# A change to a kernel

A Trainium2 kernel in raw Bass. Each change is traced through the code before it is run; then its result is given, and at the end why.

## The inputs

From the reference program:

~~~python
kernel_name = 'mk_adaln_attn_ffn_d1_seqx_r8_0d0b8c'
~~~

The reference program's inputs, by name, type and shape:

~~~text
x: float32 [64, 32, 512]
itok_B_0_15: int32 [64]
condB_codebook: float32 [64]
L0_cond_weights: float32 [16, 32, 32]
L0_attn_Wq: float32 [512, 4096]
L0_attn_bq: float32 [4096]
L0_attn_Wk: float32 [512, 4096]
L0_attn_bk: float32 [4096]
L0_attn_Wv: float32 [512, 4096]
L0_attn_bv: float32 [4096]
L0_attn_Wo: float32 [4096, 512]
L0_attn_bo: float32 [512]
L0_attn_gq: float32 [4096]
L0_attn_gk: float32 [4096]
L0_cond2_weight: float32 [512, 512]
L0_cond2_scale_log: float32 [512, 4, 1]
L0_cond2_lora_A: float32 [64, 512]
L0_cond2_lora_B: float32 [512, 64]
L0_ffn_A: float32 [8, 16, 512]
L0_ffn_B: float32 [8, 512, 16]
L0_ffn_Wr: float32 [8, 512]
L0_ffn_br: float32 [8]
~~~

## The kernel

This version passes the check below. Parts that the changes do not touch are left out, as marked.

~~~python
from contextlib import ExitStack
import concourse.bass as bass
from concourse import mybir
F32 = mybir.dt.float32
F32R = mybir.dt.float32r
I32 = mybir.dt.int32
ALU = mybir.AluOpType
ACT = mybir.ActivationFunctionType
AX = mybir.AxisListType.X
P = 128
B, C, D = 64, 32, 512
KI = D // P
TOK = B * C
HALF = TOK // 2
NT = TOK // P
NB = P // C
NCH = 4
TC = NT // NCH
CH = TC * P
H = 32
DH = 128
INNER = H * DH
S16 = 16
NP = H // 2
EPS = 1e-6
SCORE_SCALE = 1.0 / DH ** 0.5
G = 4
RANK = 64
LORA_SCALE = 32.0 / RANK
NCODE = 64
E_ = 8
R_ = 16
LR = E_ * R_ + E_
OUT_SCALE = E_ * (32.0 / R_)
BIG = 3.0e38
MAGIC = 12582912.0
LOG2E = 1.4426950408889634
LN2_HI, LN2_LO = 0.693359375, -2.12194440e-4
TAYLOR = [1 / 5040, 1 / 720, 1 / 120, 1 / 24, 1 / 6, 1 / 2, 1.0]
N_QK = 2 * H
N_V = 32
N_ST = N_QK + N_V
QUADS = 8
STEPS = NCH * NP
NG = STEPS // 4
WA = {1: 0, 2: 256, 6: 1024, 5: 1280, 7: 2048, 3: 2560}
WA_LO = {1: 512, 2: 512, 6: 512, 5: 512, 7: 256, 3: 256, 4: 256}
WV = {1: 0, 2: 3072, 5: 1536, 6: 4608, 7: 2560, 4: 5120, 3: 6144}
WV_LO = {1: 512, 2: 1024, 5: 2048, 6: 3584, 7: 4096, 4: 5632, 3: 6656}
def wa_cols(j, h):
    return (3072 + 512 * (h % 2)) if j == 4 else WA[j]
def levels_qk(s):
    return 0 if s < 5 or s > 58 else 2 if s > 6 and s % 6 == 1 else 1
def levels_v(s):
    u = s - N_QK
    if u < 5 or u >= 28:
        return {3: 1, 4: 2, 28: 1}.get(u, 0)
    return 3 if u in (23, 27) else (3, 2, 3, 2)[u % 4]
def build(nc, x_nat, x_tr, cond_w, cond_idx, codebook, wqk, wv_in, wo_in, vecs, bo, w2, scale_log,
          lora_a, lora_bt, awr, bmat, br, out_t):
    spill = nc.dram_tensor("score_spill", (H, P, NT * C), F32, kind="Internal").ap()
    v_spill = nc.dram_tensor("v_spill", (NP, NT, P, 2 * DH), F32, kind="Internal").ap()
    with ExitStack() as ctx:
        def sb(name, shape, dt=F32):
            return ctx.enter_context(nc.sbuf_tensor(name, shape, dt))
        def sem(name):
            return ctx.enter_context(nc.semaphore(name))
        vec = sb("vec", [P, H, 5])
        ident = sb("ident", [P, P])
        ones = sb("ones", [P, C])
        rqk = sb("rqk", [P, NT * C])
        br_sb = sb("br_sb", [P, E_])
        bo_sb = sb("bo_sb", [P, KI])
        cb = sb("cb", [P, NCODE])
        cbmax = sb("cbmax", [P, 2])
        thr = sb("thr", [P, NCODE + 1])
        thr_t = sb("thr_t", [P, NCODE])
        step = sb("step", [P, NCODE])
        sl = sb("sl", [P, KI * G])
        ek = sb("ek", [P, KI * G])
        er = sb("er", [P, KI * G])
        ep = sb("ep", [P, KI * G])
        e2i = sb("e2i", [P, KI * G], I32)
        gscale = sb("gscale", [P, KI * G])
        grec = sb("grec", [P, KI * G])
        idx_i = sb("idx_i", [S16, B], I32)
        row_i = sb("row_i", [S16, 1], I32)
        qv1n = sb("qv1n", [P, NT])
        qn = sb("qn", [P, NT])
        qn2 = sb("qn2", [P, NT])
        mx = sb("mx", [P, C])
# ... lines 92 to 94 left out
        snap = sb("snap", [P, 4, 512])
        qreg = sb("qreg", [P, 4096])
        accr = sb("accr", [P, 4096])
        sqst = sb("sqst", [P, 5, 512])
        with ExitStack() as mem_a:
            xs_hi = mem_a.enter_context(nc.sbuf_tensor("xs_hi", [P, 7, 2, HALF], F32R))
            xs_lo = mem_a.enter_context(nc.sbuf_tensor("xs_lo", [P, 7, 2, HALF], F32R))
            with ExitStack() as mem_qk:
                wa = mem_qk.enter_context(nc.sbuf_tensor("wa", [P, 4096], F32R))
                qk = mem_qk.enter_context(nc.sbuf_tensor("qk", [P, 4096], F32))
            with ExitStack() as mem_v:
                wv = mem_v.enter_context(nc.sbuf_tensor("wv", [P, 7168], F32R))
                vo = mem_v.enter_context(nc.sbuf_tensor("vo", [P, 2, 512], F32))
        with ExitStack() as mem_b:
            wo_main = mem_b.enter_context(nc.sbuf_tensor("wo_main", [P, 14, 2, 1024], F32R))
            ot = mem_b.enter_context(nc.sbuf_tensor("ot", [P, 2, 2, 2, CH], F32R))
            wo_tail = mem_b.enter_context(nc.sbuf_tensor("wo_tail", [P, 2, 2, 1024], F32R))
        mixw = qreg[:, 0:2048].rearrange("p (t n) -> p t n", t=NT)
        cw = qreg[0:S16, 2048:3072]
        idx_f = qreg[0:S16, 3072:3136]
        onehot = qreg[0:S16, 3136:3200]
        row_f = qreg[0:S16, 3200:3201]
        x_in = {c: t[:, k * 2048:(k + 1) * 2048].rearrange("p (t f) -> p t f", t=TC)
                for c, t, k in ((0, qk, 0), (2, qk, 1), (1, accr, 0), (3, accr, 1))}
        b12 = (sqst[:, 0, :], snap[:, 2, :], sqst[:, 0, :], qk[:, 3584:4096])
        tt = ({j: sqst[:, j, :] for j in (1, 2, 3, 4)},
              {j: qreg[:, 1536 + j * 512:2048 + j * 512] for j in (1, 2, 3, 4)})
        blk = {(name, par): qk[:, (2 * i + par) * 512:(2 * i + par + 1) * 512]
               for i, name in enumerate(("q_lo", "q_hi", "k_lo", "k_hi")) for par in range(2)}
        blk["q_lo", 2] = sqst[:, 3, :]
        acc = accr[:, :].rearrange("p (a n) -> p a n", a=2)
        stage = sqst[:, 4, :]
        a1, a3, a2 = snap[:, 0, :], snap[:, 2, :], (snap[:, 1, :], snap[:, 3, :])
        qv = (qreg[:, 0:1024], accr[:, 0:1024])
        update = (qreg[:, 1024:2048], accr[:, 2048:3072])
        qf = (qreg[:, 2048:3072], accr[:, 1024:2048])
        qm = qreg[:, 3072:4096]
        la = (qreg[0:RANK, 3072:3584], accr[0:RANK, 3072:3584])
        lbt = (qreg[0:RANK, 3584:4096], accr[0:RANK, 3584:4096])
        s_v = qreg[:, 0:2048]
        v_raw = {j: t[:, k * 512:(k + 1) * 512] for j, t, k in
                 ((1, wraw, 0), (2, wraw, 1), (4, wraw, 3), (6, s_v, 0), (5, s_v, 1), (7, s_v, 2), (3, s_v, 3))}
        v_out = {11: vo[:, 0, :], 22: vo[:, 1, :], 21: sqst[:, 0, :], 12: sqst[:, 1, :]}
        kv, kn, kn2 = sqst[:, 2, :], sqst[:, 3, :], sqst[:, 4, :]
        sc = (wraw[:, 0:1024], wraw[:, 1024:2048])
        pt = qreg[:, 0:2048].rearrange("p (a h t n) -> p a h t n", a=2, h=2, t=TC)
        vb_first = qreg[:, 3072:4096].rearrange("p (t n) -> p t n", t=TC)
        vb = [sqst[:, k:k + 2, :].rearrange("p a n -> p (a n)").rearrange("p (t n) -> p t n", t=TC) for k in (2, 0)]
        wo_raw = (accr[:, 3072:4096], accr[:, 2048:3072])
        xr = [accr[:, k:k + 2048].rearrange("p (i n) -> p i n", i=KI) for k in (0, 2048)]
        small = snap[:, :, :].rearrange("p a n -> p (a n)")
        awr_sb = small[:, 0:KI * LR].rearrange("p (i n) -> p i n", i=KI)
        b_sb = small[:, 0:D]
        lowmat = small[:, KI * LR:2 * KI * LR].rearrange("p (i n) -> p i n", i=KI)
        lmx = small[:, 1100:1104]
        lsum = small[:, 1108:1112]
        linv = small[:, 1116:1120]
        lex = small[:, 1124:1156].rearrange("p (t e) -> p t e", t=TC)
        rl = qreg[:, 2048:2048 + TC * LR].rearrange("p (t n) -> p t n", t=TC)
        low_s = qreg[:, 2624:3136].rearrange("p (t n) -> p t n", t=TC)
        low_t = qreg[:, 3136:3648]
        def wo_slot(p):
            return wo_main[:, p] if p < 14 else wo_tail[:, p - 14]
        bank = [ctx.enter_context(nc.psum_tensor(f"bank{i}", [P, 512], F32)) for i in range(8)]
        def bank_a(s):
            return bank[4 - 4 * (s % 2)]
        def bank_b(s):
            return bank[5 - 4 * (s % 2)]
        def bank_c(s):
            return bank[6 - 4 * (s % 2)]
        def values(b):
            return vb_first if b in (1, 3) else vb[b % 2]
        def pv_bank(b, r):
            return bank[4 + 2 * (b % 2) + r]
        def pv_part(b, r, h):
            return pv_bank(b, r)[:, h * 256:(h + 1) * 256].rearrange("p (t n) -> p t n", t=TC)
        def ot_part(o, r):
            return o.rearrange("p (t r n) -> p r t n", t=TC, r=2)[:, r]
        def mix_bank(g, r):
            return bank[4 * (g == 1) + r]
        def mix_block(q, j):
            src = bank[0][q * C:(q + 1) * C, :].rearrange("p (m t j) -> p j t m", m=C // NB, j=NB)[:, j]
            return mixw[j * C:(j + 1) * C, :, j * C + q:(j + 1) * C:NB], src
        ld_cond = sem("ld_cond")
        ld_x = [sem(f"ld_x{c}") for c in range(NCH)]
        ld_vec = sem("ld_vec")
        ld_code = sem("ld_code")
        ld_quant = [sem("ld_quant0"), sem("ld_quant1")]
        ld_awr = sem("ld_awr")
        ld_ffn = sem("ld_ffn")
# ... lines 185 to 193 left out
        mix_zero = sem("mix_zero")
        mix_raw = sem("mix_raw")
        mix_done = sem("mix_done")
        onehot_done = sem("onehot_done")
        vec_ready = sem("vec_ready")
        chain = sem("chain")
        mixed = sem("mixed")
        x_act = sem("x_act")
        x_dve = sem("x_dve")
        t_hi = sem("t_hi")
        t_lo = sem("t_lo")
        p_done = {j: sem(f"p{j}_done") for j in range(1, 8)}
        a1_kept = sem("a1_kept")
        a2_kept = sem("a2_kept")
        a3_kept = sem("a3_kept")
        c11_done = sem("c11_done")
        c12_done = sem("c12_done")
        c21_done = sem("c21_done")
        c22_done = sem("c22_done")
        gq_lo = sem("gq_lo")
        gq_hi = sem("gq_hi")
        sq_ready = sem("sq_ready")
        acc_done = sem("acc_done")
        scored = sem("scored")
        kept = sem("kept")
        spilled = sem("spilled")
        w_hi = {g: sem(f"w{g}_hi") for g in (1, 6, 7, 3, 4)}
        w_lo = {g: sem(f"w{g}_lo") for g in (1, 6, 7, 3, 4)}
        s_added = {g: sem(f"s{g}_added") for g in (1, 2, 3, 4)}
        v_hi = {j: sem(f"v{j}_hi") for j in range(1, 8)}
        v_lo = {j: sem(f"v{j}_lo") for j in range(1, 8)}
        sv_added = {g: sem(f"sv{g}_added") for g in (1, 2, 3, 4)}
        v_stored = {c: sem(f"v_stored{c}") for c in (11, 12, 21, 22)}
        lora_done = sem("lora_done")
        lora_used = sem("lora_used")
        w_eff_done = sem("w_eff_done")
        stat_done = sem("stat_done")
        var_ready = sem("var_ready")
        std_ready = sem("std_ready")
        rqk_ready = sem("rqk_ready")
        pt_zero = sem("pt_zero")
        sm_scaled = sem("sm_scaled")
        sm_shift = sem("sm_shift")
        sm_exp = sem("sm_exp")
        sm_rinv = sem("sm_rinv")
        p_ready = sem("p_ready")
        pt_ready = sem("pt_ready")
        pv_done = sem("pv_done")
        o_hi = sem("o_hi")
        o_lo = sem("o_lo")
        wo_hi = sem("wo_hi")
        wo_lo = sem("wo_lo")
        o_done = sem("o_done")
        o_sum = sem("o_sum")
        res_done = sem("res_done")
        low_raw = sem("low_raw")
        low_ready = sem("low_ready")
        rl_done = sem("rl_done")
        rl_kept = sem("rl_kept")
        logit_shift = sem("logit_shift")
        logit_exp = sem("logit_exp")
        low_scaled = sem("low_scaled")
        lowt_raw = sem("lowt_raw")
        lowt_done = sem("lowt_done")
        fin_raw = sem("fin_raw")
        fin_done = sem("fin_done")
        stored = sem("stored")
        def sq_q_lo(s):
            return 4 * s + 1
        def sq_k_hi(s):
            return 4 * s + 2
        def sq_k_lo(s):
            return 4 * s + 3
        def sq_q_hi(s):
            return 4 * s + 4
        SQ_DIRECT = 8
        N_SQ = 4 * N_QK
        def sq_slot(count):
            return sqst[:, (count - 1 - SQ_DIRECT) % 3, :]
        def acc_of(kind, n):
            return acc[:, kind, n * CH:(n + 1) * CH]
        def quad(s):
            return (s - N_QK) // 4
        block = ctx.enter_context(nc.Block())
        @block.sync
        def _(sp):
            def load_x(c):
                sp.dma_start(x_in[c], x_nat[:, c * TC:(c + 1) * TC, :]).then_inc(ld_x[c], 16)
            sp.dma_start(cw, cond_w).then_inc(ld_cond, 16)
            load_x(0)
            load_x(2)
            sp.dma_start(wraw[:, 0:1024], wqk[0]).then_inc(ld_raw, 16)
            load_x(1)
            load_x(3)
            sp.dma_start(br_sb[:, :], br).then_inc(ld_ffn, 16)
            sp.dma_start(bo_sb[:, :], bo).then_inc(ld_ffn, 16)
            def load_raw(h):
                sp.wait_ge(w_lo[1], h)
                sp.wait_ge(w_lo[4], h)
                sp.wait_ge(s_added[3], h)
                sp.wait_ge(s_added[4], h)
                sp.dma_start(wraw[:, 0:1024], wqk[h]).then_inc(ld_raw, 16)
            load_raw(1)
            sp.wait_ge(mixed, 4 * KI)
            sp.wait_ge(t_lo, 16)
            sp.dma_start(qv[0], w2[:, 0:1024]).then_inc(ld_quant[0], 16)
            sp.dma_start(la[0], lora_a).then_inc(ld_quant[0], 16)
            sp.dma_start(lbt[0], lora_bt).then_inc(ld_quant[0], 16)
            def load_v_raw(g, half):
                if g == 0 and half == 0:
                    sp.wait_ge(w_lo[1], H)
                    sp.wait_ge(w_lo[4], H)
                    sp.wait_ge(s_added[3], H)
                    sp.wait_ge(s_added[4], H)
                elif g == 0:
                    for k in (6, 7, 3):
                        sp.wait_ge(w_lo[k], H)
                elif half == 0:
                    sp.wait_ge(v_lo[1], g)
                    sp.wait_ge(v_lo[2], g)
                    sp.wait_ge(sv_added[4], g)
                else:
                    sp.wait_ge(v_lo[4], g)
                    sp.wait_ge(sv_added[4], g)
                sp.dma_start(wraw[:, half * 1024:(half + 1) * 1024], wv_in[g][:, half * 1024:(half + 1) * 1024])\
                  .then_inc(ld_vraw[half], 16)
            for s in range(1, N_QK):
                if s % 2 == 1 and (s + 3) // 2 < H:
                    load_raw((s + 3) // 2)
                if s == N_QK - 3:
                    load_v_raw(0, 0)
                if s == N_QK - 2:
                    load_v_raw(0, 1)
                if s % 2 == 0:
                    sp.wait_ge(kept, s // 2)
                    sp.dma_start(spill[s // 2 - 1], stage).then_inc(spilled, 16)
            sp.wait_ge(kept, H)
            sp.dma_start(spill[H - 1], stage).then_inc(spilled, 16)
            def store_v(s, c, done):
                u = s - N_QK
                pair, t0 = 2 * (u // 4) + (c // 10 - 1), 8 * (c % 10 - 1) + 2 * (u % 4)
                sp.wait_ge(done, s + 1)
                sp.dma_start(v_spill[pair, t0:t0 + 2].rearrange("t p n -> p t n"),
                             v_out[c].rearrange("p (t n) -> p t n", t=2)).then_inc(v_stored[c], 16)
# ... lines 338 to 344 left out
            def load_v(b):
                if b >= 2:
                    sp.wait_ge(pv_done, b - 1)
                c, p = b // NP, b % NP
                sp.dma_start(values(b), v_spill[p, c * TC:(c + 1) * TC].rearrange("t p n -> p t n"))\
                  .then_inc(ld_v[b % 2], 16)
            def load_wo(p):
                if p >= 2:
                    sp.wait_ge(wo_lo, p - 1)
                sp.dma_start(wo_raw[p % 2], wo_in[p]).then_inc(ld_wo[p % 2], 16)
            for s in range(N_QK, N_ST):
                u = s - N_QK
                if s == N_ST - 5:
                    for j in (1, 2):
                        sp.wait_ge(v_lo[j], QUADS)
                    sp.wait_ge(sv_added[4], QUADS)
                    sp.wait_ge(spilled, 16 * H)
                    load_scores(0)
                if s == N_ST - 4:
                    sp.wait_ge(v_lo[4], QUADS)
                    load_scores(1)
                    sp.wait_ge(rqk_ready, 1)
                    for c in (11, 12, 21, 22):
                        sp.wait_ge(v_stored[c], 16 * 8)
                    load_v(0)
                    load_wo(0)
                if s == N_ST - 2:
                    sp.wait_ge(w_eff_done, 2)
                    load_v(1)
                    load_wo(1)
                if s == N_QK:
                    store_v(s, 11, c11_done)
                store_v(s, 22, c22_done)
                if u == 1:
                    sp.wait_ge(stat_done, 1)
                    sp.dma_start(qv[1], w2[:, 1024:2048]).then_inc(ld_quant[1], 16)
                    sp.dma_start(la[1], lora_a).then_inc(ld_quant[1], 16)
                    sp.dma_start(lbt[1], lora_bt).then_inc(ld_quant[1], 16)
                if s + 1 < N_ST:
                    store_v(s + 1, 11, c11_done)
                else:
                    load_v(2)
                store_v(s, 21, c21_done)
                if s == N_ST - 1:
                    load_v(3)
                    load_wo(2)
                store_v(s, 12, c12_done)
                if u % 4 == 0 and u // 4 + 1 < QUADS:
                    load_v_raw(u // 4 + 1, 0)
                    load_v_raw(u // 4 + 1, 1)
            load_scores(2)
            load_wo(3)
            sp.wait_ge(a1_kept, N_ST)
            sp.wait_ge(c11_done, N_ST)
            sp.wait_ge(c22_done, N_ST)
            sp.wait_ge(c12_done, N_ST)
            sp.dma_start(awr_sb, awr).then_inc(ld_awr, 16)
            def load_res(c):
                if c == 0:
                    sp.wait_ge(low_raw, 2)
                elif c == 1:
                    sp.wait_ge(wo_lo, NP)
                else:
                    sp.wait_ge(stored, 16 * KI * (c - 1))
                sp.dma_start(xr[c % 2], x_tr[:, :, c * CH:(c + 1) * CH]).then_inc(ld_res[c % 2], 16)
            def store_out(c, i):
                sp.wait_ge(fin_done, c * KI + i + 1)
                sp.dma_start(out_t[:, i, c * CH:(c + 1) * CH], xr[c % 2][:, i, :]).then_inc(stored, 16)
            for b in range(2, STEPS, 2):
                c, p = b // NP, b % NP
                if b == 2:
# ... lines 416 to 440 left out
        def _(pe):
            def warm_up(count):
                for _ in range(count):
                    pe.matmul(bank[7][:, 0:P], rqk[:, 0:P], rqk[:, 0:P], start=True, stop=True)
# ... lines 445 to 468 left out
            def lora(ob):
                pe.matmul(bank[7 if ob % 2 else 3][:, :], lbt[ob // 2][:, ob * P:(ob + 1) * P], la[ob // 2],
                          start=True, stop=True).then_inc(lora_done, 1)
            def product(s, j, dst, first):
# ... lines 473 to 496 left out
            def weights_ready(s, j):
                if s < N_QK:
                    if s % 2 == 0 and j != 2 and j != 5:
                        pe.wait_ge(w_lo[j], s // 2 + 1)
                elif s % 4 == 0:
                    pe.wait_ge(v_lo[j], quad(s) + 1)
            def first_weights(s):
                return s < 2 or N_QK <= s < N_QK + 4
            def weights(s, j):
                if first_weights(s):
                    weights_ready(s, j)
            def weights_ahead(s, j):
                s, j = {6: (s, 5), 5: (s + 1, 1), 1: (s - 1, 7), 7: (s + 1, 2), 2: (s - 1, 4), 4: (s, 3), 3: (s + 1, 6)}[j]
                if s < N_ST and not first_weights(s):
                    weights_ready(s, j)
# ... lines 512 to 521 left out
            def p2(s):
                weights(s, 2)
                if s < 2:
                    pe.wait_ge(x_act, 8 * s + 8)
                    pe.wait_ge(x_dve, 14 * s + 13)
                if s >= 2:
                    pe.wait_ge(c11_done, s - 1)
                product(s, 2, bank_c(s), True)
            def p6(s):
                weights(s, 6)
                if s < 2:
                    pe.wait_ge(t_lo, 8 * s + 7)
                pe.wait_ge(a1_kept, s + 1)
                product(s, 6, bank_a(s), False)
            def p5(s):
                weights(s, 5)
                if s < 2:
                    pe.wait_ge(w_lo[6], 1)
                    pe.wait_ge(t_lo, 8 * s + 5)
                if s >= 2:
                    pe.wait_ge(c12_done, s - 1)
                product(s, 5, bank_b(s), True)
            def p7(s):
                weights(s, 7)
                if s < 2:
                    pe.wait_ge(t_lo, 8 * s + 6)
                pe.wait_ge(a2_kept, s + 1)
                product(s, 7, bank_a(s), False)
            def p4(s):
                weights(s, 4)
                if s < 2:
                    pe.wait_ge(t_lo, 8 * s + 8)
                pe.wait_ge(a3_kept, s + 1)
                product(s, 4, bank_a(s), False)
            def p3(s):
                weights(s, 3)
                pe.wait_ge(c22_done, s + 1)
                product(s, 3, bank_b(s), False)
# ... lines 560 to 579 left out
            def norm_sums():
                pe.wait_ge(acc_done, N_SQ - SQ_DIRECT)
                pe.wait_ge(kept, H)
                for t in range(NT):
                    for j in range(NB):
                        cols = slice(t * P + j * C, t * P + (j + 1) * C)
                        pe.matmul(bank[3][j * C:(j + 1) * C, t:t + 1], acc[:, 0, cols], ones[:, 0:1], start=True, stop=True)
                for j in range(NB):
                    keys = acc[:, 1, :].rearrange("p (t n) -> p t n", t=NT)[:, :, j * C:(j + 1) * C]
                    ins = pe.matmul(bank[7][j * C:(j + 1) * C, :].rearrange("p (t k) -> p t k", t=NT), ones[:, 0:C], keys,
                                    start=True, stop=True)
                ins.then_inc(stat_done, 1)
            pe.wait_ge(mix_done, NB * NB)
            mix(0)
            mix(1)
            mix(2)
            p1(0)
            p2(0)
            for s in range(N_QK):
                p6(s)
                p5(s)
                if s == 0:
                    p7(s)
                    mix(3)
                    p4(s)
                    p3(s)
                    p1(s + 1)
                    p2(s + 1)
                    continue
                p1(s + 1)
                p7(s)
                if s % 2 == 0:
                    scores(s // 2 - 1)
                p2(s + 1)
                if s in (3, 4):
                    pe.wait_ge(ld_quant[0], 48)
                    pe.wait_ge(kept, s - 2)
                    lora(s - 3)
                p4(s)
                p3(s)
            def pv(b):
                pe.wait_ge(ld_v[b % 2], 16 * (b // 2 + 1))
                pe.wait_ge(pt_ready, b + 1)
                c, p = b // NP, b % NP
                if b >= 2:
                    pe.wait_ge(o_lo, 2 * b - 2)
                elif b == 0:
                    pe.wait_ge(c21_done, N_ST - 1)
                    pe.wait_ge(c12_done, N_ST - 1)
                else:
                    pe.wait_ge(c11_done, N_ST - 1)
                    pe.wait_ge(lora_used, 4)
                if b == 6:
                    pe.wait_ge(low_ready, 2)
                if c >= 1 and p == 4:
                    pe.wait_ge(rl_kept, 2 * c)
                if c >= 1 and p == 8:
                    pe.wait_ge(lowt_done, c)
                if c >= 1 and p in (10, 12):
                    pe.wait_ge(fin_done, KI * (c - 1) + p - 8)
                for h in range(2):
                    for t in range(TC):
                        for d in range(2):
                            for r in range(2):
                                rows = slice(r * 64, (r + 1) * 64)
                                out = pv_bank(b, r)[d * 64:(d + 1) * 64, (h * TC + t) * 64:(h * TC + t + 1) * 64]
                                ins = pe.matmul(out, values(b)[rows, t, h * DH + d * 64:h * DH + (d + 1) * 64],
                                                pt[rows, b % 2, h, t, r * 64:(r + 1) * 64], start=True, stop=True)
                ins.then_inc(pv_done, 1)
            p5(N_QK)
            p6(N_QK)
            scores(H - 1)
            for s in range(N_QK, N_ST):
                if s > N_QK:
                    p6(s)
                    p5(s)
                if s + 1 < N_ST:
                    p1(s + 1)
                if s == N_QK + 1:
                    norm_sums()
                if s == N_QK + 2:
                    pe.wait_ge(ld_quant[1], 48)
                    pe.wait_ge(var_ready, 2)
                    lora(2)
                    lora(3)
                p7(s)
                if s + 1 < N_ST:
                    p2(s + 1)
                else:
                    pv(0)
                    pv(1)
                p4(s)
                p3(s)
            def project_out(b, outputs=range(KI)):
                c, p = b // NP, b % NP
                if c == 0:
                    pe.wait_ge(wo_lo, p + 1)
                pe.wait_ge(o_lo, 2 * b + 2)
                for i in outputs:
                    if b == 0:
                        pe.wait_ge((c21_done, c12_done, c11_done, lora_used)[i], 4 if i == 3 else N_ST)
                    elif p == 0:
                        pe.wait_ge(res_done, KI * (c - 1) + i + 1)
                    k = 0
                    for h in range(2):
                        col = h * D + i * P
                        for wpart, opart in ((0, 0), (0, 1), (1, 0)):
                            ins = pe.matmul(bank[i][:, :], wo_slot(p)[:, wpart, col:col + P], ot[:, b % 2, opart, h, :],
                                            start=(p == 0 and k == 0), stop=(p == NP - 1 and k == 5))
                            k += 1
                    if p == NP - 1:
                        ins.then_inc(o_sum, 1)
                    elif i == outputs[-1]:
                        ins.then_inc(o_done, 1)
            def low_product(half):
                pe.wait_ge(w_eff_done, 2)
# ... lines 696 to 702 left out
            def job_bank(c, k):
                return bank[(7, 4, 5, 6, 7, 4, 5)[k] if c == NCH - 1 else (4, 5, 4, 4, 5, 4, 5)[k]]
            def low_rank(c, half):
                pe.wait_ge(res_done, KI * (c + 1))
# ... lines 707 to 724 left out
            def transpose_low(c):
                pe.wait_ge(low_scaled, c + 1)
                for t in range(TC):
                    ins = pe.transpose(job_bank(c, 2)[:, t * P:(t + 1) * P], low_s[:, t, :], ident[:, :])
                ins.then_inc(lowt_raw, 1)
            def expert(c, i):
                if i == 0:
                    pe.wait_ge(ld_ffn, 48)
                    pe.wait_ge(lowt_done, c + 1)
                pe.matmul(job_bank(c, 3 + i)[:, :], b_sb[:, i * P:(i + 1) * P], low_t, start=True, stop=True)\
                  .then_inc(fin_raw, 1)
# ... lines 736 to 755 left out
            def hold(count):
                for _ in range(count):
                    pe.matmul(bank[0][:, :], wo_slot(NP - 1)[:, 0, 0:P], ot[:, 1, 0, 0, :], start=True, stop=True)
# ... lines 759 to 766 left out
        def _(act):
# ... lines 768 to 827 left out
            def x_differences(g):
                n, kt = g // 2, g % 2
                cols = slice(n * CH, (n + 1) * CH)
                for j, slot, made in ((1, 5, 2), (3, 7, 4), (2, 6, 5), (4, 4, 7)):
                    act.wait_ge(x_dve, 7 * g + made)
                    act.activation(xs_hi[:, slot - 1, kt, cols], tt[g % 2][j], ACT.Copy).then_inc(t_hi, 1)
# ... lines 834 to 868 left out
            def gain(name, s, ready):
                q = blk[name, s % (3 if name == "q_lo" else 2)]
                act.activation(q, q, ACT.Copy, scale=vec[:, s // 2, 3:4]).then_inc(ready, 1)
            def last_q(s):
                act.wait_ge(c12_done, s + 1)
                square(sq_q_hi(s), 0, s % 2 + 2, blk["q_hi", s % 2], None)
# ... lines 875 to 931 left out
            def exponent(q):
                act.wait_ge(sm_shift, q + 1)
                act.activation(sc[q % 2], sc[q % 2], ACT.Exp).then_inc(sm_exp, 1)
# ... lines 935 to 960 left out
            for s in range(N_QK, N_ST):
# ... lines 962 to 994 left out
                if s == N_ST - 4:
                    for j in (6, 5, 7, 3):
                        act.wait_ge(v_lo[j], QUADS)
                    act.activation(qreg[:, 0:2048], ones[:, 0:1].broadcast_to([P, 2048]), ACT.Copy, scale=0.0)\
                       .then_inc(pt_zero, 1)
                if s == N_ST - 2:
# ... lines 1001 to 1006 left out
            def low_keep(half):
                act.wait_ge(low_raw, half + 1)
                act.activation(lowmat[:, 2 * half:2 * half + 2, :], bank[4 + half][:, 0:2 * LR].rearrange("p (i n) -> p i n", i=2),
                               ACT.Copy).then_inc(low_ready, 1)
            def expert_exp(c):
                act.wait_ge(logit_shift, c + 1)
                act.activation(lex, lex, ACT.Exp).then_inc(logit_exp, 1)
            def keep_lowt(c):
                act.wait_ge(lowt_raw, c + 1)
                if c >= 1:
                    act.wait_ge(fin_raw, KI * c)
                act.activation(low_t, bank[5 if c == NCH - 1 else 4][:, :], ACT.Copy).then_inc(lowt_done, 1)
# ... lines 1019 to 1043 left out
        def _(pool):
# ... lines 1045 to 1072 left out
            def add_v(q, parts=(1, 2)):
                a11, a12, a21, a22 = (wraw[:, i * 512:(i + 1) * 512] for i in range(4))
                s2, s1, s3, s4 = (s_v[:, i * 512:(i + 1) * 512] for i in range(4))
                if 1 in parts:
                    pool.wait_ge(ld_vraw[0], 16 * (q + 1))
                    pool.wait_ge(ld_vraw[1], 16 * (q + 1))
                    if q == 0:
                        pool.wait_ge(w_eff_done, 1)
                    else:
                        for j in (6, 5, 7, 3):
                            pool.wait_ge(v_lo[j], q)
                    pool.tensor_tensor(s1, a21, a22, ALU.add).then_inc(sv_added[1], 1)
                    pool.wait_ge(sv_added[1], q + 1)
                    pool.tensor_tensor(s2, s1, a11, ALU.subtract).then_inc(sv_added[2], 1)
                if 2 in parts:
                    pool.tensor_tensor(s3, a11, a21, ALU.subtract).then_inc(sv_added[3], 1)
                    pool.wait_ge(sv_added[2], q + 1)
                    pool.tensor_tensor(s4, a12, s2, ALU.subtract).then_inc(sv_added[4], 1)
            for k in (1, 2, 3, 4):
                add_qk(k, 0)
            def t_low(g):
                n, kt = g // 2, g % 2
                cols = slice(n * CH, (n + 1) * CH)
                for i, (j, slot) in enumerate(((1, 5), (3, 7), (2, 6), (4, 4))):
                    pool.wait_ge(t_hi, 4 * g + i + 1)
                    pool.tensor_tensor(xs_lo[:, slot - 1, kt, cols], tt[g % 2][j], xs_hi[:, slot - 1, kt, cols].bitcast(F32),
                                       ALU.subtract).then_inc(t_lo, 1)
            def add_square(count, kind, n):
                if count <= SQ_DIRECT:
                    return
                pool.wait_ge(sq_ready, count)
                if count > SQ_DIRECT + 8:
                    pool.wait_ge(acc_done, count - SQ_DIRECT - 8)
                a = acc_of(kind, n)
                pool.tensor_tensor(a, a, sq_slot(count), ALU.add).then_inc(acc_done, 1)
            for g in range(4):
                t_low(g)
            for s in range(N_QK):
                if s >= 1:
                    add_square(sq_q_hi(s - 1), 0, (s - 1) % 2 + 2)
                if s == N_QK - 1:
                    add_v(0, (1,))
                add_square(sq_q_lo(s), 0, s % 2)
                if s == N_QK - 1:
                    add_v(0, (2,))
                if s == 0:
                    add_qk(1, 1)
                    add_qk(2, 1)
                    add_qk(3, 1)
                if s % 2 == 0 and s // 2 + 1 < H:
                    add_qk(4, s // 2 + 1)
                add_square(sq_k_hi(s), 1, s % 2 + 2)
                add_square(sq_k_lo(s), 1, s % 2)
                if s % 2 == 1 and (s + 3) // 2 < H:
                    for k in (1, 2, 3):
                        add_qk(k, (s + 3) // 2)
            add_square(sq_q_hi(N_QK - 1), 0, (N_QK - 1) % 2 + 2)
            def low_v(j, q):
                pool.wait_ge(v_hi[j], q + 1)
                pool.tensor_tensor(wv[:, WV_LO[j]:WV_LO[j] + 512], v_raw[j], wv[:, WV[j]:WV[j] + 512].bitcast(F32),
                                   ALU.subtract).then_inc(v_lo[j], 1)
            def scale_scores(q):
                pool.wait_ge(ld_sc[q % 2], 16 * (q // 2 + 1))
                c = q // 4
                v = sc[q % 2].rearrange("p (h n) -> p h n", h=8)
                keys = rqk[:, c * TC * C:(c + 1) * TC * C].unsqueeze(1).broadcast_to([P, 8, TC * C])
                pool.tensor_tensor(v, v, keys, ALU.mult).then_inc(sm_scaled, 1)
            def normalise(q):
                pool.wait_ge(sm_rinv, q + 1)
                v = sc[q % 2].rearrange("p (m k) -> p m k", k=C)
                pool.tensor_tensor(v, v, rinv[:, :].unsqueeze(2).broadcast_to([P, C, C]), ALU.mult).then_inc(p_ready, 1)
            for q in range(1, QUADS):
                add_v(q)
                for j in (1, 2, 6, 5, 7, 4, 3):
                    low_v(j, q)
            pool.wait_ge(rqk_ready, 1)
            scale_scores(0)
            scale_scores(1)
            normalise(0)
            def low_o(p):
                pool.wait_ge(wo_hi, p + 1)
                pool.tensor_tensor(wo_slot(p)[:, 1, :], wo_raw[p % 2], wo_slot(p)[:, 0, :].bitcast(F32), ALU.subtract)\
                    .then_inc(wo_lo, 1)
            low_o(0)
            low_o(1)
            normalise(1)
            low_o(2)
            for b in range(2, STEPS, 2):
                if b % 4 == 2 and b // 4 + 2 < NG:
                    scale_scores(b // 4 + 2)
                if b + 1 < NP:
                    low_o(b + 1)
                if b + 2 < NP:
                    low_o(b + 2)
                if b % 4 == 0 and b // 4 + 1 < NG:
                    normalise(b // 4 + 1)
        @block.vector
        def _(dve):
            chained = [0]
            def link(ins):
                chained[0] += 1
                ins.then_inc(chain, 1)
                dve.wait_ge(chain, chained[0])
            dve.wait_ge(iota_done, 1)
            link(dve.tensor_copy(row_f, row_i[:, :]))
# ... lines 1178 to 1180 left out
            def low_qk(g, h):
                col, n, src = {1: (0, 512, 0), 6: (1024, 512, 1024), 7: (2048, 256, 1536), 3: (2560, 256, 1792),
                               4: (3072 + 512 * (h % 2), 256, 768)}[g]
                dve.wait_ge(w_hi[g], h + 1)
                dve.tensor_tensor(wa[:, col + n:col + 2 * n], wraw[:, src:src + n], wa[:, col:col + n].bitcast(F32),
                                  ALU.subtract).then_inc(w_lo[g], 1)
# ... lines 1187 to 1205 left out
            def code_order(s):
                while s >= 1:
                    mid, low, high = thr[:, s:NCODE:2 * s], thr[:, 0:NCODE:2 * s], thr[:, 2 * s:NCODE + 1:2 * s]
                    link(dve.tensor_tensor(mid, mid, low, ALU.max))
                    link(dve.tensor_tensor(mid, mid, high, ALU.min))
                    s //= 2
            def code_scales(part):
                if part == 1:
                    for coef in TAYLOR[4:]:
                        link(dve.scalar_tensor_tensor(out=ep[:, :], in0=ep[:, :], scalar=coef, in1=er[:, :], op0=ALU.add, op1=ALU.mult))
                    link(dve.tensor_scalar(ep[:, :], ep[:, :], 1.0, None, ALU.add))
                    link(dve.tensor_scalar(ek[:, :], ek[:, :], 127.0, 8388608.0, ALU.add, ALU.mult))
                    link(dve.tensor_copy(e2i[:, :], ek[:, :]))
                    link(dve.tensor_tensor(gscale[:, :], ep[:, :], e2i[:, :].bitcast(F32), ALU.mult))
                    link(dve.reciprocal(grec[:, :], gscale[:, :]))
                    return
                link(dve.tensor_scalar(sl[:, :], sl[:, :], 88.0, -87.0, ALU.min, ALU.max))
                link(dve.tensor_scalar(ek[:, :], sl[:, :], LOG2E, MAGIC, ALU.mult, ALU.add))
                link(dve.tensor_scalar(ek[:, :], ek[:, :], MAGIC, None, ALU.subtract))
                link(dve.scalar_tensor_tensor(out=er[:, :], in0=ek[:, :], scalar=-LN2_HI, in1=sl[:, :], op0=ALU.mult, op1=ALU.add))
                link(dve.scalar_tensor_tensor(out=er[:, :], in0=ek[:, :], scalar=-LN2_LO, in1=er[:, :], op0=ALU.mult, op1=ALU.add))
                link(dve.tensor_scalar(ep[:, :], er[:, :], TAYLOR[0], None, ALU.mult))
                for coef in TAYLOR[1:4]:
                    link(dve.scalar_tensor_tensor(out=ep[:, :], in0=ep[:, :], scalar=coef, in1=er[:, :], op0=ALU.add, op1=ALU.mult))
# ... lines 1230 to 1235 left out
            def x_blocks(g):
# ... lines 1237 to 1239 left out
                def low(slot, src):
                    dve.tensor_tensor(xs_lo[:, slot - 1, kt, cols], src, xs_hi[:, slot - 1, kt, cols].bitcast(F32),
                                      ALU.subtract).then_inc(x_dve, 1)
                diff = tt[g % 2]
                if g >= 2:
                    dve.wait_ge(t_lo, 4 * (g - 1))
                dve.wait_ge(x_act, 4 * g + 1)
                low(1, m11)
# ... lines 1248 to 1258 left out
            def normalised(ob):
                half, at = ob // 2, slice((ob % 2) * D, (ob % 2 + 1) * D)
                rows, kept = qv[half][:, at], update[half][:, at]
                dve.wait_ge(lora_done, ob + 1)
                dve.tensor_scalar(kept, bank[7 if ob % 2 else 3][:, :], LORA_SCALE, None, ALU.mult).then_inc(lora_used, 1)
                dve.wait_ge(lora_used, ob + 1)
                link(dve.tensor_tensor(rows, rows, kept, ALU.add))
                v = rows.rearrange("p (g n) -> p g n", g=G)
                link(dve.tensor_tensor(v, v, grec[:, ob * G:(ob + 1) * G].unsqueeze(2).broadcast_to([P, G, P]), ALU.mult))
            def first_level(half):
                link(dve.tensor_scalar(qf[half], qv[half], 0.0, cb[:, 0:1], ALU.mult, ALU.add))
            def level(half, t):
                link(dve.tensor_scalar(qm, qv[half], thr[:, t + 1:t + 2], step[:, t:t + 1], ALU.is_gt, ALU.mult))
                link(dve.tensor_tensor(qf[half], qf[half], qm, ALU.add))
            def straight_through(half):
                link(dve.tensor_tensor(qf[half], qf[half], qv[half], ALU.subtract))
                link(dve.tensor_tensor(qf[half], qf[half], qv[half], ALU.add))
            def effective(half):
                v = qf[half].rearrange("p (m n) -> p m n", n=P)
                scales = gscale[:, 8 * half:8 * half + 8].unsqueeze(2).broadcast_to([P, 8, P])
                link(dve.tensor_tensor(v, v, scales, ALU.mult))
                dve.tensor_tensor(qf[half], qf[half], update[half], ALU.add).then_inc(w_eff_done, 1)
            def keep_scores(h):
                dve.wait_ge(scored, h + 1)
                if h == 0:
                    dve.wait_ge(t_lo, 16)
                else:
                    dve.wait_ge(spilled, 16 * h)
                dve.tensor_copy(stage, bank[3 + 4 * (h % 2)][:, :]).then_inc(kept, 1)
            def block_11(s):
                dve.wait_ge(p_done[2], s + 1)
                dve.wait_ge(a1_kept, s + 1)
                if s < N_QK:
                    dst = blk["q_lo", s % 3]
                    if s == 2:
                        dve.wait_ge(t_lo, 12)
                else:
                    dst = v_out[11]
                    if s == N_QK:
                        dve.wait_ge(scored, H)
                    else:
                        dve.wait_ge(v_stored[11], 16 * (s - N_QK))
                dve.tensor_tensor(dst, bank_c(s)[:, :], a1, ALU.add).then_inc(c11_done, 1)
# ... lines 1302 to 1313 left out
            def block_12(s):
                dve.wait_ge(p_done[3], s + 1)
                dve.wait_ge(a2_kept, s + 1)
                if s < N_QK:
                    dst = blk["q_hi", s % 2]
                else:
                    dst = v_out[12]
                    if s == N_QK:
                        dve.wait_ge(acc_done, N_SQ - SQ_DIRECT)
                    else:
                        dve.wait_ge(v_stored[12], 16 * (s - N_QK))
                dve.tensor_tensor(dst, bank_b(s)[:, :], a2[s % 2], ALU.add).then_inc(c12_done, 1)
            x_blocks(0)
            low_qk(1, 0)
            x_blocks(1)
            low_qk(6, 0)
            low_qk(7, 0)
            block_11(0)
            x_blocks(2)
            low_qk(4, 0)
            low_qk(3, 0)
            block_22(0)
            x_blocks(3)
            dve.wait_ge(ld_vec, 16)
            dve.tensor_tensor(vec[:, :, 3], vec[:, :, 3], vec[:, :, 4], ALU.mult).then_inc(vec_ready, 1)
            code_steps()
            taken = 0
            for s in range(N_QK):
                h = s // 2
                if s >= 1:
                    block_12(s - 1)
                if s == 1:
                    code_order(NCODE // 2)
                if s == 2:
                    code_scales(0)
                if s == 5:
                    first_level(0)
                if s == 59:
                    straight_through(0)
                if s == 60:
                    effective(0)
                if levels_qk(s):
                    level(0, taken)
                    taken += 1
                if s % 2 == 1 and h + 1 < H:
                    low_qk(6, h + 1)
                elif s % 2 == 0 and s >= 2:
                    low_qk(3, h)
                if s == N_QK - 1:
                    low_v(1)
                    low_v(2)
                if s >= 1:
                    block_22(s)
                if s % 2 == 0 and s >= 2:
                    keep_scores(s // 2 - 1)
                if s % 2 == 1 and h + 1 < H:
                    low_qk(7, h + 1)
                if s + 1 < N_QK:
                    block_11(s + 1)
                if s in (3, 4):
                    normalised(s - 3)
                if s == 2:
                    code_scales(1)
                if levels_qk(s) == 2:
                    level(0, taken)
                    taken += 1
                if s == N_QK - 1:
                    low_v(5)
# ... lines 1382 to 1396 left out
            def inverse_root(a, y, z):
                link(dve.reciprocal(y, y))
                root_step(a, y, z)
            def root_step(a, y, z):
                link(dve.tensor_tensor(z, y, y, ALU.mult))
                link(dve.scalar_tensor_tensor(out=z, in0=z, scalar=-0.5, in1=a, op0=ALU.mult, op1=ALU.mult))
                link(dve.scalar_tensor_tensor(out=y, in0=z, scalar=1.5, in1=y, op0=ALU.add, op1=ALU.mult))
            def variances():
                dve.wait_ge(stat_done, 1)
                dve.wait_ge(spilled, 16 * H)
                dve.tensor_scalar(qv1n[:, :], bank[3][:, 0:NT], 1.0 / INNER, EPS, ALU.mult, ALU.add).then_inc(var_ready, 1)
                dve.tensor_scalar(kv, bank[7][:, :], 1.0 / INNER, EPS, ALU.mult, ALU.add).then_inc(var_ready, 1)
            def norms():
                dve.wait_ge(std_ready, 1)
                inverse_root(qv1n[:, :], qn[:, :], qn2[:, :])
                link(dve.tensor_scalar(qn[:, :], qn[:, :], SCORE_SCALE, None, ALU.mult))
                dve.wait_ge(std_ready, 2)
                link(dve.reciprocal(kn, kn))
            def key_norms():
                root_step(kv, kn, kn2)
                dve.tensor_tensor(rqk[:, :].rearrange("p (t k) -> p t k", k=C), kn.rearrange("p (t k) -> p t k", k=C),
                                  qn[:, :].unsqueeze(2).broadcast_to([P, NT, C]), ALU.mult).then_inc(rqk_ready, 1)
            def shift(q):
                v = sc[q % 2].rearrange("p (m k) -> p m k", k=C)
                dve.wait_ge(sm_scaled, q + 1)
                link(dve.tensor_reduce(mx[:, :], v, AX, ALU.max))
                dve.tensor_tensor(v, v, mx[:, :].unsqueeze(2).broadcast_to([P, C, C]), ALU.subtract).then_inc(sm_shift, 1)
            def invert(q):
                v = sc[q % 2].rearrange("p (m k) -> p m k", k=C)
                dve.wait_ge(sm_exp, q + 1)
                if q >= 1:
                    dve.wait_ge(p_ready, q)
                link(dve.tensor_reduce(rsum[:, :], v, AX, ALU.add))
                dve.reciprocal(rinv[:, :], rsum[:, :]).then_inc(sm_rinv, 1)
            def transpose_p(b):
                q = b // 4
                dve.wait_ge(p_ready, q + 1)
                if b >= 2:
                    dve.wait_ge(pv_done, b - 1)
                else:
                    dve.wait_ge(pt_zero, 1)
                for j in range(NB):
                    rows = slice(j * C, (j + 1) * C)
                    src = sc[q % 2][rows, (b % 4) * 256:(b % 4 + 1) * 256].rearrange("p (h t k) -> p h t k", h=2, t=TC)
                    ins = dve.transpose(pt[rows, b % 2, :, :, j * C:(j + 1) * C], src)
                ins.then_inc(pt_ready, 1)
            def out_lo(b, r):
                dve.wait_ge(o_hi, 2 * b + r + 1)
                for h in range(2):
                    ins = dve.scalar_tensor_tensor(out=ot_part(ot[:, b % 2, 1, h, :], r), in0=pv_part(b, r, h),
                                                   scalar=vec[:, 2 * (b % NP) + h, 2:3],
                                                   in1=ot_part(ot[:, b % 2, 0, h, :].bitcast(F32), r),
                                                   op0=ALU.add, op1=ALU.subtract)
                ins.then_inc(o_lo, 1)
            taken = 0
            for s in range(N_QK, N_ST):
                u = s - N_QK
                block_22(s)
                if s + 1 < N_ST:
                    block_11(s + 1)
                if u == 1:
                    variances()
                if u == 2:
                    dve.wait_ge(ld_quant[1], 48)
                    normalised(2)
                if u == 29:
                    invert(0)
                if levels_v(s):
                    level(1, taken)
                    taken += 1
                if u == 30:
                    transpose_p(0)
                    transpose_p(1)
                if u == 31:
                    out_lo(0, 0)
                    out_lo(0, 1)
                    transpose_p(2)
                    transpose_p(3)
                block_12(s)
                if u == 2:
                    normalised(3)
                    first_level(1)
                if u == 3:
                    norms()
                if u == 4:
                    key_norms()
                for _ in range(levels_v(s) - 1):
                    level(1, taken)
                    taken += 1
                if u == 28:
                    shift(0)
                if u == 29:
                    straight_through(1)
                    effective(1)
                if u == 30:
                    shift(1)
# ... lines 1493 to 1505 left out
            def keep_low(c, half):
                dve.wait_ge(rl_done, 2 * c + half + 1)
                src = bank[(7, 4)[half] if c == NCH - 1 else 4 + half]
                dve.tensor_copy(rl[:, 2 * half:2 * half + 2, :], src[:, 0:2 * LR].rearrange("p (t n) -> p t n", t=2))\
                   .then_inc(rl_kept, 1)
            def logits(c):
                dve.wait_ge(rl_kept, 2 * c + 2)
                logit = rl[:, :, E_ * R_:LR]
                link(dve.tensor_tensor(lex, logit, br_sb[:, :].unsqueeze(1).broadcast_to([P, TC, E_]), ALU.add))
                link(dve.tensor_reduce(lmx, lex, AX, ALU.max))
                dve.tensor_tensor(lex, lex, lmx.unsqueeze(2).broadcast_to([P, TC, E_]), ALU.subtract).then_inc(logit_shift, 1)
# ... lines 1517 to 1526 left out
            def add_expert(c, i):
                dve.wait_ge(fin_raw, KI * c + i + 1)
                a = xr[c % 2][:, i, :]
                src = bank[(6, 7, 4, 5)[i] if c == NCH - 1 else 4 + i % 2]
                dve.tensor_tensor(a, src[:, :], a, ALU.add).then_inc(fin_done, 1)
# ... lines 1532 to 1565 left out
def kernel(**inputs):
# ... lines 1567 to 1576 left out
    laid = {
# ... lines 1578 to 1588 left out
        "scale_log": slices(a["L0_cond2_scale_log"].reshape(D, G)).reshape(P, -1),
        "lora_a": a["L0_cond2_lora_A"],
        "lora_bt": a["L0_cond2_lora_B"].T,
        "awr": slices(np.concatenate([a["L0_ffn_A"].reshape(E_ * R_, D).T, a["L0_ffn_Wr"].T], axis=1)),
        "bmat": a["L0_ffn_B"].transpose(0, 2, 1).reshape(E_ * R_, D),
# ... lines 1594 to 1597 left out
    for name, v in laid.items():
        v = np.ascontiguousarray(v)
        arrays[f"in_{name}"] = v
        args.append(nc.dram_tensor(f"in_{name}", v.shape, mybir.dt.from_np(v.dtype), kind="ExternalInput").ap())
    out = nc.dram_tensor("out_t", (P, KI, TOK), F32, kind="ExternalOutput").ap()
    build(nc, *args, out)
    r = run_bass_kernel_spmd(nc, [arrays], core_ids=[0])
    got = r.results[0]["out_t"]
    return got.transpose(1, 0, 2).reshape(D, TOK).T.reshape(B, C, D)
~~~

## The check

Each version is built for the chip and then run in the instruction-level simulator with its race detector on. The run must end, and the outputs must be finite and agree with the reference within bounds. A version can fail by a data race, a semaphore race, a deadlock, NaN or inf, wrong values, a read of memory that it has not written, or a refusal by the build. The simulator fills memory that was never written with NaN and refuses most reads of bytes that still belong to an earlier tile. The race detector takes semaphore waits and drains, with what follows from them, as order. Queue order serves between TensorE's matmuls and transposes, except in the row-tile case below; on another engine it does not order a compute instruction's write after an earlier compute instruction's read, whatever the distance. It also counts as data races, when nothing orders them, two engines on one PSUM bank and 32-partition quadrant, reads included; two matmuls from different row tiles of one tiling mode into one bank and quadrant; and two Pool instructions in which different Q7 cores both read or both write the same 16 partitions, the cores being counted from each operand's start partition. A wait on an engine's compute instruction covers its earlier compute instructions. Most reads of SBUF or PSUM bytes last written under another tensor's name are refused, padding included.

## Change 1, to the kernel above

~~~diff
--- before.py
+++ after.py
@@ -55,7 +55,7 @@
     u = s - N_QK
     if u < 5 or u >= 28:
         return {3: 1, 4: 2, 28: 1}.get(u, 0)
-    return 3 if u in (23, 27) else (3, 2, 3, 2)[u % 4]
+    return 3 if u in (19, 23) else (3, 2, 3, 2)[u % 4]
 def build(nc, x_nat, x_tr, cond_w, cond_idx, codebook, wqk, wv_in, wo_in, vecs, bo, w2, scale_log,
           lora_a, lora_bt, awr, bmat, br, out_t):
     spill = nc.dram_tensor("score_spill", (H, P, NT * C), F32, kind="Internal").ap()
@@ -129,8 +129,9 @@
         update = (qreg[:, 1024:2048], accr[:, 2048:3072])
         qf = (qreg[:, 2048:3072], accr[:, 1024:2048])
         qm = qreg[:, 3072:4096]
-        la = (qreg[0:RANK, 3072:3584], accr[0:RANK, 3072:3584])
-        lbt = (qreg[0:RANK, 3584:4096], accr[0:RANK, 3584:4096])
+        la = (qreg[:, 3072:3584], accr[:, 3072:3584])
+        lbt = (qreg[:, 3584:4096], accr[:, 3584:4096])
+        lora_pad = (qreg[RANK:P, 3072:4096], accr[RANK:P, 3072:4096])
         s_v = qreg[:, 0:2048]
         v_raw = {j: t[:, k * 512:(k + 1) * 512] for j, t, k in
                  ((1, wraw, 0), (2, wraw, 1), (4, wraw, 3), (6, s_v, 0), (5, s_v, 1), (7, s_v, 2), (3, s_v, 3))}
@@ -224,6 +225,7 @@
         v_lo = {j: sem(f"v{j}_lo") for j in range(1, 8)}
         sv_added = {g: sem(f"sv{g}_added") for g in (1, 2, 3, 4)}
         v_stored = {c: sem(f"v_stored{c}") for c in (11, 12, 21, 22)}
+        lora_zero = sem("lora_zero")
         lora_done = sem("lora_done")
         lora_used = sem("lora_used")
         w_eff_done = sem("w_eff_done")
@@ -297,8 +299,8 @@
             sp.wait_ge(mixed, 4 * KI)
             sp.wait_ge(t_lo, 16)
             sp.dma_start(qv[0], w2[:, 0:1024]).then_inc(ld_quant[0], 16)
-            sp.dma_start(la[0], lora_a).then_inc(ld_quant[0], 16)
-            sp.dma_start(lbt[0], lora_bt).then_inc(ld_quant[0], 16)
+            sp.dma_start(la[0][0:RANK], lora_a).then_inc(ld_quant[0], 16)
+            sp.dma_start(lbt[0][0:RANK], lora_bt).then_inc(ld_quant[0], 16)
             def load_v_raw(g, half):
                 if g == 0 and half == 0:
                     sp.wait_ge(w_lo[1], H)
@@ -378,8 +380,8 @@
                 if u == 1:
                     sp.wait_ge(stat_done, 1)
                     sp.dma_start(qv[1], w2[:, 1024:2048]).then_inc(ld_quant[1], 16)
-                    sp.dma_start(la[1], lora_a).then_inc(ld_quant[1], 16)
-                    sp.dma_start(lbt[1], lora_bt).then_inc(ld_quant[1], 16)
+                    sp.dma_start(la[1][0:RANK], lora_a).then_inc(ld_quant[1], 16)
+                    sp.dma_start(lbt[1][0:RANK], lora_bt).then_inc(ld_quant[1], 16)
                 if s + 1 < N_ST:
                     store_v(s + 1, 11, c11_done)
                 else:
@@ -613,6 +615,7 @@
                 p2(s + 1)
                 if s in (3, 4):
                     pe.wait_ge(ld_quant[0], 48)
+                    pe.wait_ge(lora_zero, 1)
                     pe.wait_ge(kept, s - 2)
                     lora(s - 3)
                 p4(s)
@@ -659,6 +662,7 @@
                     norm_sums()
                 if s == N_QK + 2:
                     pe.wait_ge(ld_quant[1], 48)
+                    pe.wait_ge(lora_zero, 2)
                     pe.wait_ge(var_ready, 2)
                     lora(2)
                     lora(3)
@@ -1345,6 +1349,8 @@
                 if s == 1:
                     code_order(NCODE // 2)
                 if s == 2:
+                    dve.wait_ge(t_lo, 16)
+                    dve.memset(lora_pad[0], 0.0).then_inc(lora_zero, 1)
                     code_scales(0)
                 if s == 5:
                     first_level(0)
@@ -1456,6 +1462,7 @@
                     block_11(s + 1)
                 if u == 1:
                     variances()
+                    dve.memset(lora_pad[1], 0.0).then_inc(lora_zero, 1)
                 if u == 2:
                     dve.wait_ge(ld_quant[1], 48)
                     normalised(2)
~~~

### Trace

1. Hunks in order.
   - `levels_v`: the quads with an extra level move from u in (23, 27) to u in (19, 23).
   - `la`, `lbt`: widened from 64 rows to 128. New `lora_pad` names rows 64 to 127, columns 3072 to 4095, of `qreg` and `accr`.
   - New semaphore `lora_zero`.
   - Two pairs of DMAs now write `la[k][0:RANK]` and `lbt[k][0:RANK]`.
   - PE waits `lora_zero` 1 before `lora(0)` and `lora(1)`, and 2 before `lora(2)` and `lora(3)`.
   - DVE at s == 2: wait `t_lo` 16, then memset `lora_pad[0]`. DVE at u == 1: after `variances()`, memset `lora_pad[1]`.

2. Does the level count still reach 63? Old: u=3 gives 1 and u=4 gives 2. For u=5 to 7 the tuple gives 2, 3, 2, so 7. u=8 to 27 are five groups of 10, so 50, plus 2 extras. u=28 gives 1. The total is 1+2+7+50+2+1 = 63. New: u=19 and u=23 both have u%4 == 3 and base 2, so again 2 extras, and 63. `taken` runs 0 to 62, `thr[:, t + 1:t + 2]` stops at column 63, and `straight_through(1)` at u == 29 follows the last level at u == 28. The one level moved from u=27 to u=19 writes only `qf[1]` and `qm`. `load_v(1)`, which reuses the bytes of `qm`, still waits `w_eff_done` 2.

3. Shapes of the product. `lora(ob)` takes `lbt[ob // 2][:, ob*P:(ob+1)*P]`, now [128,128], and `la[ob // 2]`, now [128,512]. The contraction is 128 rows, and the output is [128,512] F32, 2 KiB, one bank as before (7 or 3). The array is then addressed in full from partition 0, so no partial row tile is introduced. The DMA targets remain [64,512], matching `lora_a` and `lora_bt` as before. The memset has no input and starts at partition 64 over 64 partitions; a VectorE write to SBUF is legal there.

4. Who fills rows 64 to 127 for `lora(0)`? The memset writes columns 3072 to 4095, which is exactly `la[0]` (3072 to 3583) and `lbt[0]` (3584 to 4095). Both factors are zero there, so the added terms are 0·0. Rows 0 to 63 come from DMA and `ld_quant[0]` reaches 48 only after all three transfers: 16 for `qv[0]`, 16 and 16 for the two factors. The DMAs of the two factors and the memset share no partition, so their mutual order does not matter. All bytes carry the names `qreg` and `accr`.

5. Can memset 0 overwrite live data? The same bytes are `tt[1][3]` (3072 to 3583) and `tt[1][4]` (3584 to 4095). Their readers are ACT in `x_differences` and Pool in `t_low`. Pool increments `t_lo` four times for each g, so 16 is after `t_low(3)`, and each of its instructions first waited `t_hi`, up to 16. The ACT reads are therefore covered as well.
   DVE may itself read `tt` in `x_blocks(3)`, whose body is partly left out. The ACT item for j=4 waits `x_dve` at 7·3+7 = 28; a wait on a compute instruction covers its engine's earlier compute instructions, and the chain `x_dve` to `t_hi` to `t_lo` returns to DVE. The third low product of g=3 is within that 28 if seven increments are made per g, which agrees with `p2(1)` waiting 14+13 = 27. `idx_f`, `onehot` and `row_f` lie in rows 0 to 15, outside the pad.

6. Could `dve.wait_ge(t_lo, 16)` at s == 2 hang? The DVE reaches it after `block_12(1)`, which waits `p_done[3]` at 2. PE issues `p4(1)` before `p3(1)`, and `p4(1)` holds at `pe.wait_ge(t_lo, 8 * s + 8)`, which is 16 for s=1. So `t_lo` is already 16 when the DVE arrives. The new wait blocks nothing.

7. Does PE hang at `lora_zero` 1? At s=3 PE has issued `p3(2)` and `p2(4)`. The memset needs only `block_12(1)` and other DVE work before it, so no cycle runs back to the new wait.

8. What overwrites pad 0 before both products have read it? `levels_qk(s)` is 0 for s < 5, so `qm` is first written at s=5. By then `normalised(0)` and `normalised(1)` have run at s=3 and s=4, waiting `lora_done` 1 and 2. The widened reads in rows 64 to 127 are ended by `lora_done`, exactly as rows 0 to 63 are. The write of `qm` after the memset is also ordered through `lora_zero`, PE and `lora_done`.

9. Pad 1 lies in `accr`, columns 3072 to 4095, which is in `acc[:, 1, 1024:2048]`. Is the sum still being read? `norm_sums` reads `acc[:, 1, :]`, and its last matmul increments `stat_done`. `variances()` begins with `dve.wait_ge(stat_done, 1)`, just ahead of the memset. The Trainium skill, on TensorE, states that matmuls complete in program order, so the `keys` and `ones` products are all finished. Pool's adds were waited by PE through `acc_done` at `N_SQ - SQ_DIRECT`, so Pool is ordered too. The body of `square` is left out, but its sums reach PE through `sq_ready` and `acc_done`.

10. Does anything reach pad 1 between the memset and `lora(2)`, `lora(3)`? `update[1]` is 2048 to 3071, `qf[1]` 1024 to 2047, `qv[1]` 0 to 1023. None meets 3072. PE waits `lora_zero` 2, which only the second memset can supply, and `ld_quant[1]` 48 covers rows 0 to 63. Without the memset those rows would hold sums of squares on both sides, so the value rests on that wait, and it is there.

11. Next writer of pad 1: `load_wo(0)` writes `accr[:, 3072:4096]` at s == N_ST - 4, after `sp.wait_ge(rqk_ready, 1)`. `rqk_ready` comes from DVE `key_norms()` at u == 4, after the memset and after `normalised(3)` had waited `lora_done` 4. Both the memset and the PE reads are covered.

12. Could wait 2 deadlock? At s=66 PE waits for the DVE at u == 1. That DVE work needs `block_11(66)`, whose `p2(66)` PE issued at s=65, and `stat_done`, also from s=65. `var_ready` 2 already forced PE behind `variances()`; the memset is the next DVE instruction and adds no wait.

13. Semaphore race on `lora_zero`? Only DVE increments it. The second increment follows `stat_done`, which PE gives long after it has passed the waits for 1 at s=3 and s=4. Each threshold has one meeting increment. One more semaphore is small: the printed list and the few hidden lines come to roughly 150 against the 256 on the core, of which some are reserved.

14. Bank use is unchanged: `lora` writes bank 7 or 3 behind `kept` or `var_ready`, and the wider contraction changes only SBUF reads. `project_out` and `pv` keep their `lora_used` waits.

15. Weighing. No fault is met in the printed lines. The riskiest new access is the memset of `lora_pad[1]` over the norm accumulator, and `dve.wait_ge(stat_done, 1)` inside `variances()` closes it; for `lora_pad[0]` the line is `dve.wait_ge(t_lo, 16)`. The forecast is that the version passes, with a little doubt left for the omitted lines.

Verdict before the run: it passes the check (chance of passing: 94 in 100).

### Result

The version passed the check. It also gave the right result on a Trainium2 chip.

## Why change 1 passed

A near version failed with a data race:

~~~text
RaceCondition: Serialization hazard (Pool instruction with Q7 core 4 writing SBUF partitions 64-79 then Pool instruction with Q7 core 0 writing SBUF partitions 64-79): the earlier instruction is Pool instruction #31 and engine Pool is only synchronized with Pool instructions through #23 when the current instruction issues; two Q7 cores both reading, or both writing, the same 16 SBUF partitions at the same time can corrupt data and hang the Pool engine (seen on trn2 hardware). Make the Pool engine wait for the earlier instruction's completion before it issues the current one.
Earlier instruction:
[cut]
~~~

From that version to this one:

~~~diff
--- before.py
+++ after.py
@@ -1112,5 +1112,4 @@
             for g in range(4):
                 t_low(g)
-            pool.memset(lora_pad[0], 0.0).then_inc(lora_zero, 1)
             for s in range(N_QK):
                 if s >= 1:
@@ -1147,6 +1146,4 @@
                 v = sc[q % 2].rearrange("p (m k) -> p m k", k=C)
                 pool.tensor_tensor(v, v, rinv[:, :].unsqueeze(2).broadcast_to([P, C, C]), ALU.mult).then_inc(p_ready, 1)
-            pool.wait_ge(stat_done, 1)
-            pool.memset(lora_pad[1], 0.0).then_inc(lora_zero, 1)
             for q in range(1, QUADS):
                 add_v(q)
@@ -1353,4 +1350,6 @@
                     code_order(NCODE // 2)
                 if s == 2:
+                    dve.wait_ge(t_lo, 16)
+                    dve.memset(lora_pad[0], 0.0).then_inc(lora_zero, 1)
                     code_scales(0)
                 if s == 5:
@@ -1464,4 +1463,5 @@
                 if u == 1:
                     variances()
+                    dve.memset(lora_pad[1], 0.0).then_inc(lora_zero, 1)
                 if u == 2:
                     dve.wait_ge(ld_quant[1], 48)
~~~

The rule comes from the check's text and the message. Two Pool instructions in which different Q7 cores write the same 16 partitions need a wait or an explicit drain between them, the cores being counted from each operand's start partition.

`lora_pad` starts at partition `RANK` = 64. The near version zeroed it with `pool.memset(lora_pad[0], 0.0)` directly after `t_low(g)`. Core 0 of the memset then writes partitions 64-79, while core 4 of an earlier Pool instruction starting at partition 0 writes the same partitions. Pool was synchronized with itself only through #23, and the message names #31. That is likely one of the `t_low` subtractions; its details are cut. The bytes need not overlap.

Here `dve.memset(lora_pad[0], 0.0)` runs on the Vector engine, so the Pool rule does not apply. `dve.wait_ge(t_lo, 16)` orders it after all sixteen `t_low` instructions and the `tt` reads. The second pad moved too. `dve.wait_ge(stat_done, 1)` in `variances()` puts its memset after the reads of `acc[:, 1, :]`. `pe.wait_ge(lora_zero, 1)` and `pe.wait_ge(lora_zero, 2)` hold the products until rows 64 to 127 are zero. Whether the second Pool memset would also have been refused is not run.

The trace in hindsight. The forecast was right. Steps 5 and 9 decided it: `t_lo` 16 and `stat_done` order the two memsets, and steps 4 and 10 give the zero rows their writer and their wait.

Step 13 is false in its count: "roughly 150". The printed declarations give 114 with `lora_zero`, and the left-out ones that other printed lines use (`ld_raw`, `ld_vraw`, `ld_sc`, `ld_v`, `ld_wo`, `ld_res`, `iota_done`) add 12 and bring it to 126, still under the 256 on the core, of which some are reserved.

Step 3 checked that a VectorE write from partition 64 is legal, but no step named the Pool-core hazard that this engine choice avoids. Step 5 leaned on the left-out part of `x_blocks`, step 9 on `square`; the result settles both doubts for this kernel.

To carry over. When a change adds an instruction on a slice that starts at a partition other than 0, check which engine issues it: on Pool the Q7 cores are counted from that start, so it needs a wait or an explicit drain after earlier Pool work if different cores both read, or both write, the same 16 partitions. On any engine, check the wait that orders it after the buffer's last readers.
